# A change to a kernel

A Trainium2 kernel in raw Bass. Each change is traced through the code before it is run; then its result is given, and at the end why.

## The inputs

From the reference program:

~~~python
kernel_name = 'mk_perceiver_d2_seqx_r4_6875f8'
~~~

The reference program's inputs, by name, type and shape:

~~~text
x: float32 [2, 256, 256]
ctx_1024: float32 [2, 4096, 256]
L0_xattn_Wq: float32 [256, 512]
L0_xattn_Wk: float32 [256, 512]
L0_xattn_Wv: float32 [256, 512]
L0_xattn_Wo: float32 [512, 256]
L0_xattn_bo: float32 [256]
L0_attn_wq: float32 [256, 256]
L0_attn_wk: float32 [256, 256]
L0_attn_wv: float32 [256, 256]
L0_attn_wgq: float32 [256, 128]
L0_attn_wgk: float32 [256, 128]
L0_attn_wgv: float32 [256, 128]
L0_attn_r_out_w: float32 [128, 256]
L0_attn_gate_local_w: float32 [16, 16]
L0_attn_gate_remote_w: float32 [16, 16]
L0_attn_w_out: float32 [256, 256]
L0_ffn_gate_w: float32 [256, 8]
L0_ffn_w1: float32 [8, 256, 1024]
L0_ffn_b1: float32 [8, 1024]
L0_ffn_w2: float32 [8, 1024, 256]
L0_ffn_b2: float32 [8, 256]
L1_xattn_wq: float32 [256, 256]
L1_xattn_bq: float32 [256]
L1_xattn_wk: float32 [256, 256]
L1_xattn_bk: float32 [256]
L1_xattn_wv: float32 [256, 256]
L1_xattn_bv: float32 [256]
L1_xattn_wo: float32 [256, 256]
L1_xattn_bo: float32 [256]
L1_attn_w: float32 [256]
L1_attn_u: float32 [256]
L1_attn_mix_k: float32 [256]
L1_attn_mix_v: float32 [256]
L1_attn_mix_r: float32 [256]
L1_attn_Wk: float32 [256, 256]
L1_attn_Wv: float32 [256, 256]
L1_attn_Wr: float32 [256, 256]
L1_attn_Wo: float32 [256, 256]
L1_ffn_Wr: float32 [8, 256]
L1_ffn_W1: float32 [8, 256, 1024]
L1_ffn_W2: float32 [8, 1024, 256]
~~~

## The kernel

This version passes the check below. Parts that the changes do not touch are left out, as marked.

~~~python
import numpy as np
import concourse.bass as bass
from concourse import mybir
from contextlib import ExitStack
F32 = mybir.dt.float32
BF16 = mybir.dt.bfloat16
F32R = mybir.dt.float32r
U32 = mybir.dt.uint32
ALU = mybir.AluOpType
ACT = mybir.ActivationFunctionType
AX = mybir.AxisListType
B, S, D = 2, 256, 256
# ... lines 13 to 15 left out
CHUNK = 512
NCH = CTX // CHUNK
KT = CHUNK // 128
# ... lines 19 to 22 left out
UNITS = 4
CHUNKS = UNITS * NCH
LAG = NCH + 1
STEPS = CHUNKS + LAG
HPU0, HPU1 = 4, 8
TURNED = CHUNKS // 2
VRING = 10
ERING = LAG + 1
# ... lines 31 to 36 left out
def is_turned(g):
    return 0 <= g < CHUNKS and g // NCH % 2 == 0
def turned_up_to(g):
    return sum(is_turned(n) for n in range(g + 1))
def perceiver(nc, ins, out):
    ctx = ExitStack()
    with ctx:
# ... lines 44 to 63 left out
        def at(name, start, shape, dt=F32):
            return nc.alloc_sbuf_tensor_at(name, [128, *shape], dt, offset=base + 4 * start)
        arena = at("arena", 0, [20480])[:]
        q_hi, q_hh, q_lm = (at(f"q_{part}", 20480 + 4096 * n, [16, S], F32R) for n, part in enumerate(("hi", "hh", "lm")))
        c_hi, c_lo = (at(f"c_{part}", 32768 + 1024 * n, [2, CHUNK], F32R) for n, part in enumerate(("hi", "lo")))
        w_split = at("w_split", 34816, [4, 1024], F32R)
        wk_hi, wk_lo, wv_hi, wv_lo = (w_split[:, n, :].rearrange("p (f n) -> p f n", f=2) for n in range(4))
# ... lines 71 to 75 left out
        k0 = at("k0", 0, [LAG, HPU0, CHUNK], F32R)
        v0 = at("v0", 18432, [LAG, KT, 256])
        w0 = at("w0", 27648, [HPU0, CHUNK], F32R)
# ... lines 79 to 84 stand in the diff
        raw0 = at("raw0", 15360, [3, 2, 512])
        oT0 = qT
        wout0 = at("wout0", 34816, [4, D])
        c1 = [(at("c_hi1", 38912, [2, CHUNK], F32R), at("c_lo1", 43008, [2, CHUNK], F32R)), (c_hi, c_lo)]
        ef1 = at("ef1", 0, [ERING, 2, CHUNK], F32R)
        v1 = at("v1", 10240, [VRING, KT, 16, 17])
        st1 = at("st1", 21120, [4, CHUNK], F32R)
# ... lines 92 to 104 left out
        split_ctx = nc.dram_tensor("split_ctx", (B, NCH, 2, 128, 2 * CHUNK), F32).ap()
        bank = [ctx.enter_context(nc.psum_tensor(f"bank{i}", [128, 512], F32)) for i in (0, 1)]
        score = [ctx.enter_context(nc.psum_tensor(f"score{i}", [128, 1024], F32)) for i in range(2)]
# ... lines 108 to 115 left out
        set0 = phase("set0", "wk wv wq w0 whl qp q wo op res bias")
# ... lines 117 to 122 left out
            def n(self, key, count):
                return count + self.base[key]
# ... lines 125 to 133 left out
        CROSS = "ctx tr ch cl cw cr0 cr1 kp kh kl vp v ms red m mt mr md qh qs ql s p av st0 st1 st2 st3 acc accd d dc rd o ob"
        total0 = dict(ctx=16 * TURNED, tr=2 * TURNED, ch=2 * TURNED, cl=2 * TURNED, cw=32 * TURNED, cr0=16 * TURNED, cr1=16 * TURNED, kp=2 * CHUNKS, kh=2 * CHUNKS, kl=2 * CHUNKS,
                      vp=2 * CHUNKS, v=2 * CHUNKS, ms=8 * CHUNKS, red=8 * CHUNKS, m=UNITS, mt=UNITS, mr=UNITS, md=16 * UNITS,
# ... lines 137 to 139 left out
        a0 = Phase(cross_sems, {k: 0 for k in total0})
        a1 = Phase(cross_sems, total0)
        ln_counts = dict(var=1, std=1, xn=TT, tr=1, xT=2)
        ln_sems = {k: sem(f"ln_{k}") for k in ln_counts}
        LN = [Phase(ln_sems, {k: n * total for k, total in ln_counts.items()}) for n in range(6)]
# ... lines 145 to 151 stand in the diff
        def query_bank1(j):
            return score[0][:, 0:S] if j == 0 else mix[:, 0:S]
        def query_bank(j):
            return score[1][:, 512 * j:512 * j + S] if j < 2 else mix[:, 0:S]
        def values1(u, i):
# ... lines 157 to 162 stand in the diff
            if t // NCH % 2 == 0:
                return [(), (0, 1), (), (2, 3, 4, 5), (), (), (), ()], (4, 6), 3
            return [(), (0, 1), (), (2, 3), (4, 5), (), (), ()], (5, 7), 4
        def done0(t, use):
            kind, n = use[0], int(use[1:] or 0)
            if kind == "d":
                return ("dc", (t - LAG) // NCH) if t > LAG and (t - LAG) % NCH == 0 else None
            if kind == "m":
                return ("red", 8 * (t - 1) + n + 1) if LAG <= t <= CHUNKS else None
            if kind == "t":
                return ("cl", 2 * half_index(t + 1) + n + 1) if is_turned(t + 1) else None
            return ({"k": "kl", "v": "v"}[kind], 2 * t + n + 1) if 0 <= t < CHUNKS else None
        def done1(t, use):
            kind, n = use[0], int(use[1:])
            if kind == "m":
                return ("red", 16 * (t - 1) + n + 1) if LAG <= t <= CHUNKS else None
            if not 0 <= t < CHUNKS:
                return None
            if kind == "v":
# ... lines 182 to 191 stand in the diff
        def bank_of(a, t, use):
            return ring[place_of(a, t, use)]
        def freed(a, t, use):
            place, done = place_of(a, t, use), done0 if a is a0 else done1
            earlier = uses_of(a, t)[:uses_of(a, t).index(use)]
# ... lines 197 to 255 left out
        cm = once("cm", dict(a0="sp", a1="sp", b0="sp", b1="sp", h="pe", g="act", y="pe", yc="dve"), "lp t ex c xh xl pa pw pm pmc tr trc s res iota wr")
# ... lines 257 to 288 left out
        rw_y, rw_x = (at(f"rw_{k}", 3072 * n, [3, 2, B, S]) for n, k in enumerate("yx"))
        rw_k, rw_v, rw_uk, rw_sr, rw_no, rw_A, rw_A2, rw_B2, rw_num, rw_den, rw_out = (
            at(f"rw_{k}", 6144 + 1024 * n, [2, B, S]) for n, k in enumerate("k v uk sr no A A2 B2 num den out".split()))
        rw_o, rw_p, rw_q = (at(f"rw_{k}", 17408 + 1032 * n, [2, B, S + 1]) for n, k in enumerate("o p q".split()))
# ... lines 293 to 306 left out
        before = P[:, 3, 0:128]
        @program.sync
        def _(sp):
# ... lines 310 to 313 left out
            def cross0():
                a = a0
# ... lines 316 to 318 left out
                        sp.wait_ge(a["tr"], a.n("tr", 2 * half_index(g)))
                    sp.dma_start(c_in[:], chunks[half_index(g)]).then_inc(a["ctx"], 16)
                def store_split(g):
# ... lines 322 to 334 stand in the diff
                        sp.wait_ge(a["kl"], a.n("kl", 2 * g + 2))
                    if g:
                        sp.wait_ge(a["s"], a.n("s", 4 * (g - 1) + h + 1))
                    sp.dma_start(w0[0:64, h, :].bitcast(F32), k0[rows, g % LAG, h, :].bitcast(F32)).then_inc(a[f"st{h}"], 16)
                context(0)
                for n, w in ((1, "Wk"), (0, "Wq"), (2, "Wv")):
                    sp.dma_start(raw0[:, n, :, :], ins[f"L0_xattn_{w}"].rearrange("(f p) n -> p f n", p=128)).then_inc(set0[w.lower()], 16)
                sp.dma_start(row[0:1, 0:D], ins["L0_xattn_bo"].rearrange("(a n) -> a n", a=1)).then_inc(set0["bias"], 16)
                context(1)
# ... lines 344 to 349 stand in the diff
                    if is_turned(t + 2):
# ... lines 351 to 357 stand in the diff
                        sp.dma_start(wout0[:], ins["L0_xattn_Wo"].rearrange("(k p) n -> p k n", p=128)).then_inc(set0["wo"], 16)
                        attention_weights()
            def load_split1(g):
                a, (u, i) = a1, divmod(g, NCH)
                if g >= 2:
                    before_u, before_i = divmod(g - 2, NCH)
                    if before_u % 2 == 0:
                        sp.wait_ge(a["vp"], a.n("vp", values1(before_u, before_i) + 2))
                    else:
                        sp.wait_ge(a["kp"], a.n("kp", g - 1))
                for part in range(2):
                    sp.dma_start(c1[g % 2][part][:].rearrange("p f n -> p (f n)").bitcast(F32), split_ctx[u // 2, i, part]).then_inc(a[f"cr{g % 2}"], 16)
            def weights1():
                for n, w in enumerate(("w", "u", "mix_k", "mix_v", "mix_r")):
                    for f in range(2):
                        sp.dma_start(rw_vec[:, n, f:f + 1], ins[f"L1_attn_{w}"][128 * f:128 * f + 128].rearrange("(p a) -> p a", a=1)).then_inc(rw["w"], 16)
                for n, w in enumerate(("wq", "wk", "wv")):
                    sp.dma_start(nat1[:, n, :, :], ins[f"L1_xattn_{w}"].rearrange("(o p) n -> p o n", p=128)).then_inc(set1["w"], 16)
                sp.dma_start(wo_nat[:], ins["L1_xattn_wo"].rearrange("(o p) n -> p o n", p=128)).then_inc(set1["w"], 16)
                sp.wait_ge(a0["cw"], a0.n("cw", 32 * TURNED))
                load_split1(0)
                sp.dma_start(row[0:1, 0:D], ins["L1_xattn_bo"].rearrange("(a n) -> a n", a=1)).then_inc(set1["bias"], 16)
                for n, w in enumerate(("bq", "bk")):
# ... lines 381 to 389 left out
            def cross1():
                stage_free(3)
                for g in range(1, CHUNKS):
                    load_split1(g)
                    if g == LAG:
                        sp.wait_ge(set1["wop"], 2)
                        for n, w in enumerate(("Wk", "Wv", "Wr", "Wo")):
                            sp.dma_start(rw_nat[:, n], ins[f"L1_attn_{w}"].rearrange("(o p) n -> p o n", p=128)).then_inc(rw["w"], 16)
            def attention_weights():
                for n, w in enumerate(("wq", "wk", "wv")):
                    sp.dma_start(la_wqkv[:, n], ins[f"L0_attn_{w}"].rearrange("(f p) n -> p f n", p=128)).then_inc(la["w"], 16)
                for n, w in enumerate(("wgq", "wgk", "wgv")):
# ... lines 402 to 407 left out
                for n, w in enumerate(("gate_local_w", "gate_remote_w")):
# ... lines 409 to 459 left out
        def _(pool):
# ... lines 461 to 514 left out
            def cross1():
# ... lines 516 to 518 left out
                pool.memset(v1[:, :, :, :, 16:17], 1.0).then_inc(set1["ones"], 1)
                pool.wait_ge(set1["ones"], 1)
                def queries(u):
                    if u >= 2:
                        pool.wait_ge(a["s"], a.n("s", 8 * NCH * (u - 1)))
                    for k in range(4):
                        pool.wait_ge(a["qh"], a.n("qh", 8 * u + 2 * k + 2))
                        for block in (0, 2):
                            if u or k or block:
                                pool.wait_ge(a["qs"], a.n("qs", 8 * u + 2 * k + block // 2))
                            pool.tensor_copy(qs1[32 * block:32 * block + 32, u % 2, 2 * k:2 * k + 2, :],
                                             masked_queries1(u)[32 * k:32 * k + 32, 2 * k:2 * k + 2, :].bitcast(F32)).then_inc(a["qs"], 1)
                    pool.wait_ge(a["qs"], a.n("qs", 8 * u + 8))
                def stage_keys(g, k):
# ... lines 533 to 537 left out
                    for block, part in ((0, 0), (1, 0), (2, 1)):
                        pool.tensor_copy(st1[32 * block:32 * block + 32, k, :], ef1[rows, g % ERING, part, :].bitcast(F32)).then_inc(a[f"st{k}"], 16)
# ... lines 540 to 548 left out
                queries(0)
                high_queries(1)
                for g in range(CHUNKS):
                    if g % NCH == 2 and g // NCH + 1 < UNITS:
                        queries(g // NCH + 1)
# ... lines 554 to 618 left out
        def _(act):
# ... lines 620 to 628 left out
            def turned(n):
                ln = LN[n]
                act.wait_ge(ln["tr"], ln.n("tr", 1))
                act.activation(xnT[:, 0, :], bank[0][:], ACT.Copy).then_inc(ln["xT"], 1)
            def layer_norm(n):
                deviation(n)
                turned(n)
            def context_high(g, f):
                a = a0
# ... lines 638 to 644 stand in the diff
                for f in range(2):
                    context_high(0, f)
                act.wait_ge(set0["wk"], 16)
                act.activation(wk_hi, raw0[:, 1, :, :], ACT.Copy).then_inc(set0["w0"], 1)
                turned(0)
                act.wait_ge(set0["wv"], 16)
                act.activation(wv_hi, raw0[:, 2, :, :], ACT.Copy).then_inc(set0["w0"], 1)
            def cross0():
                a = a0
                def weights_of(u):
                    return unit_of(u)[1]
                def scaled_queries(j):
                    b, n = divmod(j, 4)
                    act.wait_ge(set0["qp"], j + 1)
                    act.activation(qT[:, n, S * b:S * b + S], query_bank(j), ACT.Copy, scale=64 ** -0.5).then_inc(set0["q"], 1)
                def queries(u, h):
                    b, half = unit_of(u)
                    rows = slice(64 * (h % 2), 64 * (h % 2) + 64)
                    act.wait_ge(set0["q"], min(2 * u + 2, 8))
                    if u == 3 and h == 0:
                        act.wait_ge(a["s"], a.n("s", 4 * NCH))
                    for dst in (slice(0, 64), slice(64, 128)):
                        act.activation(qh0[dst, u % 3, h, :], qT[rows, 2 * half + h // 2, S * b:S * b + S], ACT.Copy).then_inc(a["qh"], 1)
# ... lines 668 to 676 left out
                def keys(g, n):
                    src = bank_of(a, g, f"k{n}")
                    act.wait_ge(a["kp"], a.n("kp", 2 * g + n + 1))
                    act.activation(k0[0:64, g % LAG, 2 * n, :], src[0:64], ACT.Copy)
                    act.activation(k0[64:128, g % LAG, 2 * n + 1, :], src[64:128], ACT.Copy).then_inc(a["kh"], 1)
                def values(g, n):
                    act.wait_ge(a["vp"], a.n("vp", 2 * g + n + 1))
                    act.activation(v0[:, g % LAG, 2 * n:2 * n + 2, :].rearrange("p k d -> p (k d)"), bank_of(a, g, f"v{n}")[:],
                                   ACT.Copy).then_inc(a["v"], 1)
                def shift_row(u):
                    if u:
                        act.wait_ge(a["md"], a.n("md", 16 * u))
                    act.wait_ge(a["mt"], a.n("mt", u + 1))
                    act.activation(shift[0:8, :], score[1][0:8, 0:128], ACT.Copy).then_inc(a["mr"], 1)
                    act.wait_ge(a["mr"], a.n("mr", u + 1))
                    act.dma_start(ql0[64:65, u % 2, :, :].rearrange("a h q -> a (h q)").bitcast(F32), shift[0:8, :].bitcast(F32)).then_inc(a["md"], 16)
                def mixed(u):
                    b, half = unit_of(u)
                    act.wait_ge(a["av"], a.n("av", 2 * NCH * (u + 1)))
                    act.activation(oT0[:, 2 * half:2 * half + 2, S * b:S * b + S], mix[:].rearrange("p (n q) -> p n q", n=2),
                                   ACT.Copy).then_inc(a["ob"], 1)
                def sums(u):
                    act.wait_ge(a["d"], a.n("d", u + 1))
                    if u:
                        act.wait_ge(a["o"], a.n("o", u))
# ... lines 702 to 713 stand in the diff
                        for h in range(HPU0):
                            weights(g, h)
                    if t < CHUNKS:
                        for n in range(2):
                            keys(t, n)
                    if 1 <= t <= 6:
                        scaled_queries(t + 1)
                    if t % NCH == 0 and 0 < t <= CHUNKS:
# ... lines 722 to 733 stand in the diff
                act.activation(shift[0:1, 0:1], ones[0:1, 0:1], ACT.Sqrt)
                for n in range(3):
                    act.wait_ge(set1["wT"], n + 1)
                    pt = score[n // 2][:, 512 * (n % 2):512 * (n % 2) + 512]
                    if n == 2:
                        act.activation(wqT1[:], pt.rearrange("p (f n) -> p f n", f=2), ACT.Copy).then_inc(set1["wTc"], 1)
                    else:
                        hi = (wk_hi, wv_hi)[n]
                        act.activation(hi[:, :, 0:256], pt.rearrange("p (f n) -> p f n", f=2), ACT.Copy).then_inc(set1["w0"], 1)
            def cross1():
# ... lines 744 to 751 left out
                def keys(g):
                    half = unit_of(g // NCH)[1]
                    act.wait_ge(a["kp"], a.n("kp", g + 1))
                    act.activation(ef1[:, g % ERING, 0, :], bank_of(a, g, "k0")[:], ACT.Identity, bias=bias[:, 2 + half:3 + half]).then_inc(a["kh"], 1)
                def values(u, i, n):
                    count = values1(u, i) + n + 1
                    act.wait_ge(a["vp"], a.n("vp", count))
                    act.activation(v1[:, (NCH * (u // 2) + i) % VRING, 2 * n:2 * n + 2, :, 0:16],
                                   bank_of(a, NCH * u + i, f"v{n}")[:].rearrange("p (k h d) -> p k h d", k=2, h=16), ACT.Copy).then_inc(a["v"], 1)
                def shift_row(u):
                    if u:
                        act.wait_ge(a["md"], a.n("md", 16 * u))
                    act.wait_ge(a["mt"], a.n("mt", u + 1))
                    act.activation(shift[0:16, :], score[1][0:16, 0:128], ACT.Copy).then_inc(a["mr"], 1)
                    act.wait_ge(a["mr"], a.n("mr", u + 1))
                    act.dma_start(qs1[96:97, u % 2, :, :].rearrange("a h q -> a (h q)").bitcast(F32), shift[0:16, :].bitcast(F32)).then_inc(a["md"], 16)
                def mixed(u):
                    b, half = unit_of(u)
                    act.wait_ge(a["av"], a.n("av", 8 * NCH * (u + 1)))
                    act.activation(oT1[:, 2 * half:2 * half + 2, S * b:S * b + S], mix[:].rearrange("p (n q) -> p n q", n=2),
                                   ACT.Copy).then_inc(a["ob"], 1)
                def sums(u):
# ... lines 774 to 776 left out
                    act.activation(den1[:], score[1][:, 0:512].rearrange("p (n q) -> p n q", n=2), ACT.Copy).then_inc(a["dc"], 1)
                for t in range(STEPS):
                    g = t - LAG
                    u, i = divmod(t, NCH)
                    if g < 0:
                        keys(t)
                        if u % 2 == 0:
                            values(u, i, 0)
                            values(u, i, 1)
                        if t in (4, 5):
                            act.wait_ge(set1["wop"], t - 3)
                            act.activation(wout1[:, 2 * (t - 4):2 * (t - 4) + 2, :], mix[:].rearrange("p (k n) -> p k n", k=2), ACT.Copy).then_inc(set1["wTc"], 1)
                        if t == NCH:
                            shift_row(0)
# ... lines 791 to 796 left out
                    for n in range(8):
                        weights(g, n)
                        if t < CHUNKS:
                            if n == slots_of(t)[2] and (i or u % 2 == 0):
                                keys(t)
                            if i and n in (5, 7) and u % 2 == 0:
                                values(u, i, n // 2 - 2)
                    if i == 0:
                        if t <= CHUNKS:
                            shift_row(u - 1)
# ... lines 807 to 810 left out
                        if t < CHUNKS and u % 2 == 0:
                            values(u, i, 0)
                            values(u, i, 1)
            def local_attention():
                act.wait_ge(la["pd"], 1)
                for f in range(2):
                    act.wait_ge(la["pj"], 2 * f + 1)
                    act.activation(la_QT[:, f, :], score[f][:, 0:TOK], ACT.Copy).then_inc(la["pa"], 1)
                    act.wait_ge(la["pj"], 2 * f + 2)
                    act.activation(la_KT[:, f, WIN:], score[f][:, TOK:2 * TOK], ACT.Copy).then_inc(la["pa"], 1)
                    act.wait_ge(la["pa"], 3 * f + 1)
                    act.activation(la_Qm[:, 4 * f, :, 0, :], la_QT[:, f, :].rearrange("p (n q) -> p n q", q=WIN), ACT.Copy, scale=la_maskq[:, 0:1]).then_inc(la["pa"], 1)
                act.wait_ge(la["pj"], 5)
                act.activation(la_GQT[:], bank[2][:], ACT.Copy).then_inc(la["pa"], 1)
                act.wait_ge(la["gp"], 1)
                act.activation(la_gate[:], bank[3][:, 384:512].rearrange("p (n w a) -> p n w a", w=2, a=PAIRS), ACT.Sigmoid).then_inc(la["ga"], 1)
                for n in range(2):
                    act.wait_ge(la["pv"], 3 + n)
                    act.activation(la_V[:, 4 + 2 * n:6 + 2 * n, :, 0:HD], bank[2 + n][:].rearrange("p (w h d) -> p w h d", w=2, d=HD), ACT.Copy).then_inc(la["pa"], 1)
                def exponentials(n):
# ... lines 831 to 834 left out
                    for k in range(PAIRS):
                        part = la_S[:, n % 3, 128 * k:128 * k + 128]
                        last = act.activation(part, part, ACT.Exp, bias=la_m[:, n % 3, k:k + 1])
                    last.then_inc(la["e"], 1)
                def turned_context(n):
# ... lines 840 to 843 left out
                    act.activation(la_cT[:, blk // 2 % 2, :, WIN * (blk % 2):WIN * (blk % 2) + WIN],
                                   bank[1][:, 128 * (blk % 2):128 * (blk % 2) + 128].rearrange("p (r q) -> p r q", r=2), ACT.Copy).then_inc(la["ctc"], 1)
                exponentials(0)
                for n in range(len(LA_UNITS)):
# ... lines 848 to 851 left out
                    for k in range(2):
                        act.wait_ge(la["tr"], 2 * n + k + 1)
                        act.activation(la_PT[:, n % 2, 512 * k:512 * k + 512], bank[2 + k][:], ACT.Copy).then_inc(la["pt"], 1)
# ... lines 855 to 857 left out
            def dense_mixture():
                def high_w1(e):
                    act.wait_ge(em["w"], em.n("w", 16 * e + 16))
                    act.wait_ge(em["h"], em.n("h", FM * e))
                    act.activation(w1_hi, w1raw, ACT.Copy).then_inc(em["w1h"], 1)
                def expert(e, last=False):
                    for m in range(FM):
# ... lines 865 to 867 left out
                        if m == 1:
                            act.wait_ge(em["w2"], em.n("w2", 16 * e + 16))
                            act.wait_ge(em["y"], em.n("y", TT * e))
                            act.activation(w2_hi, w2raw, ACT.Copy).then_inc(em["w2h"], 1)
# ... lines 872 to 882 left out
            def rwkv():
# ... lines 884 to 887 left out
                for n in range(3):
                    for f in range(2):
                        act.activation(rw_y[:, n, f, :, 1:S], xt[:, f, :, 0:S - 1], ACT.Copy, scale=rw_rest[:, n, f:f + 1]).then_inc(rw["y"], 1)
                for m in range(2):
                    act.wait_ge(rw["pj"], m + 1)
                    act.activation(rw_k[:, m].rearrange("p b t -> p (b t)"), score[0][:, 512 * m:512 * m + 512], ACT.Copy).then_inc(rw["kv"], 1)
                    act.activation(rw_uk[:, m].rearrange("p b t -> p (b t)"), score[0][:, 512 * m:512 * m + 512], ACT.Identity, bias=rw_vec[:, 1, m:m + 1]).then_inc(rw["kv"], 1)
                for m in range(2):
                    act.wait_ge(rw["pj"], m + 3)
                    act.activation(rw_v[:, m].rearrange("p b t -> p (b t)"), score[1][:, 512 * m:512 * m + 512], ACT.Copy).then_inc(rw["kv"], 1)
# ... lines 898 to 907 left out
            def chunk_mixture():
                act.wait_ge(LN[5]["xn"], LN[5].n("xn", TT))
                act.activation(xn_hi, xn, ACT.Copy).then_inc(cm["xh"], 1)
                act.wait_ge(cm["t"], cm.n("t", 1))
                act.activation(tw[:, 1, :], tw[:, 0, :], ACT.Exp).then_inc(cm["ex"], 1)
                for n in range(4):
                    act.wait_ge(cm["pm"], cm.n("pm", n + 1))
                    act.activation(permT[:, n // 2, 512 * (n % 2):512 * (n % 2) + 512], score[n // 2][:, 512 * (n % 2):512 * (n % 2) + 512],
                                   ACT.Copy).then_inc(cm["pmc"], 1)
# ... lines 917 to 952 left out
        def _(pe):
# ... lines 954 to 961 left out
            def turn(g, f):
                a = a0
                if f == 0:
                    pe.wait_ge(a["ctx"], a.n("ctx", 16 * half_index(g) + 16))
                dst = place_free(a, g - 1, f"t{f}")
                for k in range(KT):
                    last = nc.tensor.transpose(dst[:, 128 * k:128 * k + 128], c_in[:, k, 128 * f:128 * f + 128], ident[:])
                last.then_inc(a["tr"], 1)
            def place_free(a, t, use):
                before_it = freed(a, t, use)
                if before_it:
                    pe.wait_ge(a[before_it[0]], a.n(*before_it))
                return bank_of(a, t, use)
            def three(dst, pairs):
                for n, (l, r) in enumerate(pairs):
                    last = mm(dst, l, r, start=(n == 0), stop=(n == len(pairs) - 1))
                return last
            def project(dst, cols_of_k, hi, lo, wk):
                (k_hi, k_lo), cols = wk, cols_of_k
                return three(dst, [(w[:, f, cols], v[:, f, :]) for f in range(2) for w, v in ((k_hi, hi), (k_hi, lo), (k_lo, hi))])
            def project_values(dst, k, hi, lo, cols):
                keys = slice(128 * k, 128 * k + 128)
                return three(dst, [(v[:, f, keys], w[:, f, cols]) for f in range(2) for v, w in ((hi, wv_hi), (hi, wv_lo), (lo, wv_hi))])
# ... lines 985 to 989 left out
            def cross0():
                a = a0
                def scores(g, h):
# ... lines 993 to 1001 left out
                    for k in range(KT):
                        o, keys = score[h % 2][:, S * k:S * k + S], slice(128 * k, 128 * k + 128)
                        mm(o, k0[:, g % LAG, h, keys], qh0[:, u % 3, h, :], start=True, stop=False)
                        last = mm(o, w0[0:65, h, keys], ql0[0:65, u % 2, h, :], start=False, stop=True)
                    last.then_inc(a["s"], 1)
                def maxima(g, h):
# ... lines 1008 to 1012 left out
                    early = g + 1 < LAG
                    if early and 4 * g + h >= 2:
                        pe.wait_ge(a["red"], a.n("red", 8 * g + 2 * h - 2))
                    for q in range(2):
                        dst = score[h % 2][:, 512 * q:512 * q + 512] if early else place_free(a, g + 1, f"m{2 * h + q}")[:]
                        mm(dst, qh0[:, u % 3, h, 128 * q:128 * q + 128], k0[:, g % LAG, h, :], start=True, stop=True).then_inc(a["ms"], 1)
                def mixture(g, n):
                    u, i = divmod(g, NCH)
                    if i == 0 and n == 0:
                        if u == 0:
                            pe.wait_ge(set0["q"], 8)
# ... lines 1024 to 1027 left out
                    for k in range(KT):
                        for j in range(2):
                            h = 2 * n + j
                            last = mm(mix[64 * j:64 * j + 64, S * n:S * n + S], v0[:, g % LAG, k, 64 * h:64 * h + 64],
                                      P[:, h, S * k:S * k + S], start=False, stop=False, skip_group_check=True, tile_position=(0, 64 * j))
                    last.then_inc(a["av"], 1)
                def keys(g, n):
                    half = unit_of(g // NCH)[1]
                    if n == 0 and is_turned(g):
                        pe.wait_ge(a["cl"], a.n("cl", 2 * half_index(g) + 2))
                    elif n == 0:
# ... lines 1039 to 1050 stand in the diff
                    if u:
                        pe.wait_ge(a["p"], a.n("p", 4 * NCH * u))
                    nc.tensor.transpose(score[1][0:8, 0:128], mneg[:, 0:8], ident[:]).then_inc(a["mt"], 1)
                def sums(u):
# ... lines 1055 to 1057 left out
                    dst = place_free(a, NCH * (u + 1) + LAG, "d")
                    for h in range(HPU0):
                        n, j = divmod(h, 2)
                        for k in range(2):
                            last = mm(dst[64 * j:64 * j + 64, S * n:S * n + S], ones[:, 0:64], sum0[:, h, S * k:S * k + S],
                                      start=(k == 0), stop=(k == 1), tile_position=(0, 64 * j))
                    last.then_inc(a["d"], 1)
                def queries(j):
                    b, n = divmod(j, 4)
                    if j > 2:
                        pe.wait_ge(set0["q"], j)
                    for f in range(2):
                        last = mm(query_bank(j), raw0[:, 0, f, 128 * n:128 * n + 128], xnT[:, f, S * b:S * b + S], start=(f == 0), stop=(f == 1))
                    last.then_inc(set0["qp"], 1)
                pe.wait_ge(set0["whl"], 1)
                for t in range(STEPS):
                    g = t - LAG
                    if t == 1:
                        pe.wait_ge(set0["q"], 2)
                    if g > 0 and g % NCH == 0:
                        sums(g // NCH - 1)
                    for h in range(HPU0):
                        if g >= 0:
                            scores(g, h)
                        if 1 <= t <= CHUNKS:
                            maxima(t - 1, h)
# ... lines 1084 to 1091 stand in the diff
                            keys(t, 1)
                        if t % NCH == 0 and t <= CHUNKS:
                            shift_row(t // NCH - 1)
                        mixture(g, 0)
                        mixture(g, 1)
                    if t == 0:
                        pe.wait_ge(set0["wq"], 16)
                        pe.wait_ge(LN[0]["xT"], LN[0].n("xT", 2))
                        queries(0)
# ... lines 1101 to 1112 stand in the diff
                pe.wait_ge(set0["bias"], 16)
                output(set0, a, oT0, wout0, sums)
            def output(setup, a, oT, wout, sums):
# ... lines 1116 to 1150 left out
            def cross1():
                a = a1
                def queries(j):
                    b, n = divmod(j, 2)
                    if j >= 2:
                        pe.wait_ge(set1["q"], j)
                    for f in range(2):
                        last = mm(query_bank1(j), wqT1[:, f, 128 * n:128 * n + 128], xnT[:, f, S * b:S * b + S], start=(f == 0), stop=(f == 1))
                    last.then_inc(set1["qp"], 1)
# ... lines 1160 to 1187 left out
                def maxima(g, h):
# ... lines 1189 to 1193 left out
                    early = g + 1 < LAG
                    if early and 8 * g + h >= 2:
                        pe.wait_ge(a["red"], a.n("red", 16 * g + 2 * h - 2))
                    for q in range(2):
                        dst = score[h % 2][:, 512 * q:512 * q + 512] if early else place_free(a, g + 1, f"m{2 * h + q}")[:]
                        mm(dst, masked_queries1(u)[:, h, 128 * q:128 * q + 128], ef1[:, g % ERING, 0, :], start=True, stop=True).then_inc(a["ms"], 1)
                def mixture(g, blocks):
                    u, i = divmod(g, NCH)
                    for n in blocks:
# ... lines 1203 to 1211 left out
                        for j in range(4):
                            h = 8 * (u % 2) + 4 * quad + j
                            last = mm(mix[32 * j:32 * j + 17, S * quad:S * quad + S], v1[:, (NCH * (u // 2) + i) % VRING, k, h, :],
# ... lines 1215 to 1217 left out
                def keys(g, products=range(6)):
                    half, (hi, lo) = unit_of(g // NCH)[1], c1[g % 2]
                    cols = slice(128 * half, 128 * half + 128)
                    for k in products:
                        f, (w, c) = k // 3, ((wk_hi, hi), (wk_hi, lo), (wk_lo, hi))[k % 3]
                        if k == 0:
                            pe.wait_ge(a[f"cr{g % 2}"], a.n(f"cr{g % 2}", 32 * (g // 2) + 32))
                            place_free(a, g, "k0")
                        last = mm(bank_of(a, g, "k0")[:], w[:, f, cols], c[:, f, :], start=(k == 0), stop=(k == 5))
                        if k == 5:
                            last.then_inc(a["kp"], 1)
                def values(g, n):
                    dst = place_free(a, g, f"v{n}")
                    for k in (2 * n, 2 * n + 1):
                        last = project_values(dst[:, 256 * (k % 2):256 * (k % 2) + 256], k, *c1[g % 2], slice(0, 256))
                    last.then_inc(a["vp"], 1)
                def shift_row(u):
                    pe.wait_ge(a["m"], a.n("m", u + 1))
                    if u:
                        pe.wait_ge(a["p"], a.n("p", 8 * NCH * u))
                    nc.tensor.transpose(score[1][0:16, 0:128], mneg[:, 0:16], ident[:]).then_inc(a["mt"], 1)
# ... lines 1239 to 1315 left out
            def local_attention():
                pe.wait_ge(la["w"], 432)
                pe.wait_ge(LN[1]["xT"], LN[1].n("xT", 2))
                def project(dst, pairs):
                    for k, (l, r) in enumerate(pairs):
                        last = mm(dst, l, r, start=(k == 0), stop=(k == len(pairs) - 1))
                    return last
                def values(n):
                    if n == 2:
                        pe.wait_ge(la["ga"], 1)
                    for k in range(2):
                        w = 2 * n + k
                        if w:
                            last = project(bank[n][:, 256 * k:256 * k + 256],
                                           [(xnT[:, f, WIN * (w - 1):WIN * (w + 1)], la_wqkv[:, 2, f, :]) for f in range(2)])
                        else:
                            for r in range(2):
                                for f in range(2):
                                    mm(bank[0][64 * r:64 * r + 64, 0:256], xnT[:, f, 0:WIN], la_wqkv[:, 2, f, :], start=(f == 0), stop=(f == 1), tile_position=(0, 64 * r))
                    last.then_inc(la["pv"], 1)
# ... lines 1336 to 1344 left out
                def scores(n):
                    kind, k = LA_UNITS[n]
                    dst = score[n % 2]
# ... lines 1348 to 1358 left out
                def turn(n):
                    pe.wait_ge(la["e"], n + 1)
                    for k in range(2):
                        if n:
                            pe.wait_ge(la["pt"], 2 * n - 1 + k)
                        else:
                            pe.wait_ge(la["pa"], 8 + k)
                        for j in range(4):
                            last = nc.tensor.transpose(bank[2 + k][:, 128 * j:128 * j + 128],
                                                       la_S[:, n % 3, 512 * k + 128 * j:512 * k + 128 * j + 128], ident[:])
                        last.then_inc(la["tr"], 1)
# ... lines 1370 to 1417 left out
                for f in range(2):
                    for w in range(2):
                        project(score[f][:, TOK * w:TOK * w + TOK], [(la_wqkv[:, w, k, 128 * f:128 * f + 128], xnT[:, k, :]) for k in range(2)]).then_inc(la["pj"], 1)
                project(bank[2][:], [(la_wg[:, 0, f, :], xnT[:, f, :]) for f in range(2)]).then_inc(la["pj"], 1)
# ... lines 1422 to 1493 left out
            def rwkv():
                pe.wait_ge(LN[4]["xT"], LN[4].n("xT", 2))
                for n in range(3):
                    for f in range(2):
                        pe.wait_ge(rw["mx"], 2 * n + f + 2)
                        for m in range(2):
                            dst = (score[0][:, 512 * m:512 * m + 512], score[1][:, 512 * m:512 * m + 512], bank[2 + m][:])[n]
# ... lines 1501 to 1512 left out
            def chunk_mixture():
# ... lines 1514 to 1525 left out
                for t in range(TT):
                    pe.wait_ge(cm["pa"], cm.n("pa", t + 1))
                    for n in range(4):
                        f, half = n // 2, n % 2
                        for part in (xn_hi, xn_lo):
                            last = mm(score[f][:, 512 * half:512 * half + 512], part[:, t, 128 * f:128 * f + 128],
                                      PA[:, t, 512 * half:512 * half + 512], start=(t == 0 and part is xn_hi),
                                      stop=(t == TT - 1 and part is xn_lo))
# ... lines 1534 to 1580 left out
            turn(0, 0)
            turn(0, 1)
# ... lines 1583 to 1603 left out
        def _(dve):
# ... lines 1605 to 1628 left out
                v.tensor_copy(xnT[:, 1, :], bank[1][:]).then_inc(ln["xT"], 1)
                dve.wait_ge(ln["xT"], ln.n("xT", 2))
            def layer_norm(n):
# ... lines 1632 to 1638 stand in the diff
                dve.wait_ge(a["ms"], a.n("ms", per_chunk * g + 2 * h + 2))
                v.tensor_reduce(mx[:, 0, g, 2 * h:2 * h + 2], score[h % 2][:].rearrange("p (q k) -> p q k", q=2), AX.X, ALU.max).then_inc(a["red"], 2)
            def low_weights(setup, n, lo, src, hi):
                dve.wait_ge(setup["w0"], n + 1)
                v.tensor_tensor(lo, src, hi.bitcast(F32), ALU.subtract).then_inc(setup["whl"], 1)
# ... lines 1644 to 1659 left out
            def cross0():
                a = a0
                def reduce(g, h):
                    u, i = divmod(g, NCH)
                    for q in range(2):
                        n = 2 * h + q
                        dve.wait_ge(a["ms"], a.n("ms", 8 * g + n + 1))
                        v.tensor_reduce(mx0[:, u % 2, i, n:n + 1], bank_of(a, g + 1, f"m{n}")[:], AX.X, ALU.max).then_inc(a["red"], 1)
# ... lines 1668 to 1672 left out
                def low_keys(g, n):
                    src = bank_of(a, g, f"k{n}")
                    dve.wait_ge(a["kh"], a.n("kh", 2 * g + n + 1))
                    v.tensor_tensor(k0[64:128, g % LAG, 2 * n, :], src[0:64], k0[0:64, g % LAG, 2 * n, :].bitcast(F32), ALU.subtract)
                    v.tensor_tensor(k0[0:64, g % LAG, 2 * n + 1, :], src[64:128], k0[64:128, g % LAG, 2 * n + 1, :].bitcast(F32),
                                    ALU.subtract).then_inc(a["kl"], 1)
                def low_queries(u, h):
                    b, half = unit_of(u)
                    rows = slice(64 * (h % 2), 64 * (h % 2) + 64)
# ... lines 1682 to 1704 left out
                        dve.wait_ge(a["accd"], a.n("accd", 2 * g + 1))
                        v.tensor_tensor(sum0[:, 3, :], sum0[:, 3, :], high, ALU.add).then_inc(a["accd"], 1)
                def context_of(g):
# ... lines 1708 to 1715 stand in the diff
                    for h in range(HPU0):
                        if LAG <= t <= CHUNKS:
# ... lines 1718 to 1728 stand in the diff
                        divide(a, g // NCH - 1, oT0, den0[:]).then_inc(a["o"], 1)
                    if g == CHUNKS - 1:
                        for h in (1, 2, 3):
                            last_sums(h)
                    elif g >= 0:
                        sums(g)
                    if is_turned(t + 1):
# ... lines 1736 to 1741 left out
                residual(set0)
# ... lines 1743 to 1746 left out
            def weights1():
                for n, (lo, hi) in enumerate(((wk_lo, wk_hi), (wv_lo, wv_hi))):
                    low_weights(set1, n, lo[:, :, 0:256], score[0][:, 512 * n:512 * n + 512].rearrange("p (f n) -> p f n", f=2), hi[:, :, 0:256])
            def cross1():
                a = a1
                def scaled_queries(j):
                    b, n = divmod(j, 2)
                    dve.wait_ge(set1["qp"], j + 1)
                    v.tensor_scalar(qT1[:, n, S * b:S * b + S], query_bank1(j), bias[:, n:n + 1], 16 ** -0.5, ALU.add, ALU.mult).then_inc(set1["q"], 1)
# ... lines 1756 to 1760 left out
                def low_queries(u, h):
                    b, half = unit_of(u)
                    rows = slice(32 * (h // 2), 32 * (h // 2) + 32)
# ... lines 1764 to 1768 left out
                def reduce(g, h):
                    u, i = divmod(g, NCH)
                    for q in range(2):
                        n = 2 * h + q
                        dve.wait_ge(a["ms"], a.n("ms", 16 * g + n + 1))
                        v.tensor_reduce(mx1[:, u % 2, i, n:n + 1], bank_of(a, g + 1, f"m{n}")[:], AX.X, ALU.max).then_inc(a["red"], 1)
# ... lines 1775 to 1779 left out
                def low_keys(g):
                    half = unit_of(g // NCH)[1]
                    dve.wait_ge(a["kh"], a.n("kh", g + 1))
                    v.scalar_tensor_tensor(out=ef1[:, g % ERING, 1, :], in0=bank_of(a, g, "k0")[:], scalar=bias[:, 2 + half:3 + half],
# ... lines 1784 to 1791 left out
                def finish_part(u, part, h):
                    b, half = unit_of(u)
                    den = den1[:].rearrange("p n q -> p (n q)")
                    if part == 1:
# ... lines 1796 to 1801 left out
                    if part == 2 and h % 4 == 1:
# ... lines 1803 to 1807 left out
                    if part == 3 and h % 4 == 1:
# ... lines 1809 to 1813 left out
                scaled_queries(0)
                high_queries(0)
                for t in range(STEPS):
                    g = t - LAG
                    u, i = divmod(t, NCH)
                    for h in range(HPU1):
                        if LAG <= t <= CHUNKS:
                            reduce(t - 1, h)
                        if 1 <= t < LAG:
                            reduce_early(a, mx1, 16, t - 1, h)
                        if (t < LAG and h == 1) or ((i or u % 2 == 0) and LAG <= t < CHUNKS and h == slots_of(t)[2] + 1):
# ... lines 1825 to 1827 left out
                    if 1 <= t <= 3:
                        scaled_queries(t)
# ... lines 1830 to 2147 left out
~~~

## The check

Each version is built for the chip and then run in the instruction-level simulator with its race detector on. The run must end, and the outputs must be finite and agree with the reference within bounds. A version can fail by a data race, a semaphore race, a deadlock, NaN or inf, wrong values, a read of memory that it has not written, or a refusal by the build. The simulator fills memory that was never written with NaN and refuses most reads of bytes that still belong to an earlier tile. The race detector takes semaphore waits and drains, with what follows from them, as order. Queue order serves between TensorE's matmuls and transposes, except in the row-tile case below; on another engine it does not order a compute instruction's write after an earlier compute instruction's read, whatever the distance. It also counts as data races, when nothing orders them, two engines on one PSUM bank and 32-partition quadrant, reads included; two matmuls from different row tiles of one tiling mode into one bank and quadrant; and two Pool instructions in which different Q7 cores both read or both write the same 16 partitions, the cores being counted from each operand's start partition. A wait on an engine's compute instruction covers its earlier compute instructions. Most reads of SBUF or PSUM bytes last written under another tensor's name are refused, padding included.

## Change 1, to the kernel above

~~~diff
--- before.py
+++ after.py
@@ -79,6 +79,7 @@
         sum0 = at("sum0", 29696, [HPU0, 512])
         qh0 = at("qh0", 31744, [3, HPU0, S], F32R)
         c_hi0, c_lo0 = c0 = [at(f"c_{part}0", 41984 + 1024 * n, [2, CHUNK], F32R) for n, part in enumerate(("hi", "lo"))]
+        c_first = [at(f"c_first_{part}", 46080 + 1024 * n, [2, CHUNK], F32R) for n, part in enumerate(("hi", "lo"))]
         ql0 = at("ql0", 48128, [2, HPU0, S], F32R)
         den0 = at("den0", 50176, [2, S])
         mx0 = at("mx0", 50688, [2, NCH, 8])
@@ -145,7 +146,9 @@
         ring = (bank[0], bank[2], bank[3])
         mix = bank[1]
         order0 = ["d", *(f"m{n}" for n in range(8)), "k0", "k1", "v0", "v1", "t0", "t1"]
+        opening0 = ["k0", "k1", "t0", "t1", "v0", "v1"]
         place0 = {use: n % 3 for n, use in enumerate(order0)}
+        opening_place0 = {use: (n + 1) % 3 for n, use in enumerate(opening0)}
         order1 = [*(f"m{n}" for n in range(16)), "k0", "v0", "v1"]
         def output_bank(n):
             return bank[2 + n][:, 0:D] if n < 2 else score[0][:, 512 * (n - 2):512 * (n - 2) + D]
@@ -157,6 +160,8 @@
             return 2 * (NCH * (u // 2) + i)
         def masked_queries1(u):
             return qm1[:] if u % 2 == 0 else qm1b[:, :, 256:512]
+        def split0(g):
+            return c_first if g <= NCH and g % 2 == 0 else c0
         def slots_of(t):
             if t >= CHUNKS or t % (2 * NCH) == NCH:
                 return [()] * 8, (4, 6), 3
@@ -182,10 +187,12 @@
                 return ("v", values1(t // NCH, t % NCH) + n + 1) if t // NCH % 2 == 0 else None
             return ("kl", t + 1)
         def uses_of(a, t):
-            return order0 if a is a0 else order1
+            if a is a0:
+                return opening0 if 0 <= t < NCH else order0
+            return order1
         def place_of(a, t, use):
             if a is a0:
-                return place0[use]
+                return (opening_place0 if 0 <= t < NCH else place0)[use]
             if use[0] == "m":
                 return 1 + int(use[1:]) % 2
             return 0 if t >= LAG else {"k0": 0, "v0": 1, "v1": 2}[use]
@@ -322,13 +329,13 @@
                     u, i = divmod(g, NCH)
                     sp.wait_ge(a["cl"], a.n("cl", 2 * half_index(g) + 2))
                     for part in range(2):
-                        sp.dma_start(split_ctx[u // 2, i, part], c0[part][:].rearrange("p f n -> p (f n)").bitcast(F32)).then_inc(a["cw"], 16)
+                        sp.dma_start(split_ctx[u // 2, i, part], split0(g)[part][:].rearrange("p f n -> p (f n)").bitcast(F32)).then_inc(a["cw"], 16)
                 def load_split(g):
                     u, i = divmod(g, NCH)
-                    sp.wait_ge(a["vp"], a.n("vp", 2 * g))
+                    sp.wait_ge(a["vp"], a.n("vp", 2 * (g if g > NCH + 1 else g - 1)))
                     sp.wait_ge(a["cw"], a.n("cw", 32 * turned_up_to(g)))
                     for part in range(2):
-                        sp.dma_start(c0[part][:].rearrange("p f n -> p (f n)").bitcast(F32), split_ctx[u // 2, i, part]).then_inc(a[f"cr{g % 2}"], 16)
+                        sp.dma_start(split0(g)[part][:].rearrange("p f n -> p (f n)").bitcast(F32), split_ctx[u // 2, i, part]).then_inc(a[f"cr{g % 2}"], 16)
                 def stage_keys(g, h):
                     rows = slice(64 * (h % 2), 64 * (h % 2) + 64)
                     if h == 0:
@@ -344,6 +351,8 @@
                 store_split(0)
                 for t in range(STEPS):
                     g = t - LAG + 1
+                    if t == NCH:
+                        load_split(t + 1)
                     if 0 <= g < CHUNKS:
                         for h in range(HPU0):
                             stage_keys(g, h)
@@ -351,7 +360,7 @@
                         context(t + 2)
                     if is_turned(t + 1):
                         store_split(t + 1)
-                    if t + 1 < CHUNKS and not is_turned(t + 1):
+                    if t + 1 < CHUNKS and not is_turned(t + 1) and t != NCH:
                         load_split(t + 1)
                     if t == CHUNKS:
                         sp.wait_ge(a["vp"], a.n("vp", 2 * CHUNKS))
@@ -638,7 +647,7 @@
                 act.wait_ge(a["tr"], a.n("tr", 2 * half_index(g) + f + 1))
                 if f == 0 and is_turned(g - 1):
                     act.wait_ge(a["cw"], a.n("cw", 32 * turned_up_to(g - 1)))
-                act.activation(c_hi0[:, f, :], bank_of(a, g - 1, f"t{f}")[:], ACT.Copy).then_inc(a["ch"], 1)
+                act.activation(split0(g)[0][:, f, :], bank_of(a, g - 1, f"t{f}")[:], ACT.Copy).then_inc(a["ch"], 1)
             def weights0():
                 act.activation(bias[:, 0:TT], ones[:, 0:TT], ACT.Sqrt)
                 deviation(0)
@@ -702,12 +711,6 @@
                     act.activation(den0[:], bank[0][:].rearrange("p (n q) -> p n q", n=2), ACT.Copy).then_inc(a["dc"], 1)
                 for t in range(STEPS):
                     g = t - LAG
-                    if t == 1:
-                        scaled_queries(0)
-                        scaled_queries(1)
-                        act.wait_ge(set0["q"], 2)
-                        for h in range(HPU0):
-                            queries(0, h)
                     if g > 0 and g % NCH == 0:
                         sums(g // NCH - 1)
                     if g >= 0:
@@ -722,12 +725,27 @@
                         shift_row(t // NCH - 1)
                     if g >= 0 and g % NCH == NCH - 1:
                         mixed(g // NCH)
-                    if t < CHUNKS:
+                    if t == 0:
+                        scaled_queries(0)
+                        scaled_queries(1)
+                        queries(0, 0)
+                    if t < NCH:
+                        if is_turned(t + 1):
+                            for f in range(2):
+                                context_high(t + 1, f)
+                        values(t, 0)
+                        if t == 0:
+                            queries(0, 1)
+                        values(t, 1)
+                        if t == 0:
+                            queries(0, 2)
+                            queries(0, 3)
+                    elif t < CHUNKS:
                         for n in range(2):
                             values(t, n)
-                    if is_turned(t + 1):
-                        for f in range(2):
-                            context_high(t + 1, f)
+                        if is_turned(t + 1):
+                            for f in range(2):
+                                context_high(t + 1, f)
                     if t % NCH in (2, 3, 4, 5) and t // NCH + 1 < UNITS:
                         queries(t // NCH + 1, t % NCH - 2)
             def weights1():
@@ -1039,12 +1057,12 @@
                         pe.wait_ge(a[f"cr{g % 2}"], a.n(f"cr{g % 2}", 32 * (half_index(g) // 2) + 32))
                     dst = place_free(a, g, f"k{n}")
                     tile = 128 * (2 * half + n)
-                    project(dst[:], slice(tile, tile + 128), *c0, (wk_hi, wk_lo)).then_inc(a["kp"], 1)
+                    project(dst[:], slice(tile, tile + 128), *split0(g), (wk_hi, wk_lo)).then_inc(a["kp"], 1)
                 def values(g, n):
                     half = unit_of(g // NCH)[1]
                     dst = place_free(a, g, f"v{n}")
                     for k in (2 * n, 2 * n + 1):
-                        last = project_values(dst[:, 256 * (k % 2):256 * (k % 2) + 256], k, *c0, slice(256 * half, 256 * half + 256))
+                        last = project_values(dst[:, 256 * (k % 2):256 * (k % 2) + 256], k, *split0(g), slice(256 * half, 256 * half + 256))
                     last.then_inc(a["vp"], 1)
                 def shift_row(u):
                     pe.wait_ge(a["m"], a.n("m", u + 1))
@@ -1084,8 +1102,6 @@
                         if g < 0 and h:
                             if h < 3:
                                 keys(t, h - 1)
-                            if h == 3 and t == NCH:
-                                shift_row(0)
                     if g >= 0:
                         if t < CHUNKS:
                             keys(t, 0)
@@ -1101,12 +1117,17 @@
                         queries(1)
                     if 1 <= t <= 6:
                         queries(t + 1)
+                    if t < NCH and is_turned(t + 1):
+                        turn(t + 1, 0)
+                        turn(t + 1, 1)
                     if t < CHUNKS:
                         if t == 0:
                             pe.wait_ge(set0["whl"], 2)
                         values(t, 0)
+                        if t == NCH:
+                            shift_row(0)
                         values(t, 1)
-                    if is_turned(t + 1):
+                    if t >= NCH and is_turned(t + 1):
                         turn(t + 1, 0)
                         turn(t + 1, 1)
                 pe.wait_ge(set0["wo"], 16)
@@ -1632,7 +1653,7 @@
                 normalise(n)
                 turned(n)
             def context_low(g, f):
-                a, (hi, lo) = a0, c0
+                a, (hi, lo) = a0, split0(g)
                 dve.wait_ge(a["ch"], a.n("ch", 2 * half_index(g) + f + 1))
                 v.tensor_tensor(lo[:, f, :], bank_of(a, g - 1, f"t{f}")[:], hi[:, f, :].bitcast(F32), ALU.subtract).then_inc(a["cl"], 1)
             def reduce_early(a, mx, per_chunk, g, h):
@@ -1708,8 +1729,8 @@
                     for f in range(2):
                         context_low(g, f)
                 context_of(0)
+                low_weights(set0, 0, wk_lo, raw0[:, 1, :, :], wk_hi)
                 turned(0)
-                low_weights(set0, 0, wk_lo, raw0[:, 1, :, :], wk_hi)
                 low_weights(set0, 1, wv_lo, raw0[:, 2, :, :], wv_hi)
                 for t in range(STEPS):
                     g = t - LAG
@@ -1718,11 +1739,11 @@
                             reduce(t - 1, h)
                         if 1 <= t < LAG:
                             reduce_early(a, mx0, 8, t - 1, h)
-                        if t < LAG and h in (1, 2):
+                        if t < NCH and h in (1, 2):
                             low_keys(t, h - 1)
                     if t % NCH == 0 and 0 < t <= CHUNKS:
                         maximum(t // NCH - 1)
-                    if LAG <= t < CHUNKS:
+                    if NCH <= t < CHUNKS:
                         low_keys(t, 0)
                         low_keys(t, 1)
                     if g > 0 and g % NCH == 0:
~~~

### Trace

**Step 1, the hunks in order.**
- `c_first`: two F32R tiles at words 46080 and 47104, 1024 words each, ending at 48128 where `ql0` starts.
- `opening0`/`opening_place0`: a new bank order for 0 <= t < NCH.
- `split0(g)`: `c_first` for even g up to NCH, else `c0`.
- `uses_of`, `place_of`: select the opening table.
- SP: `store_split` and `load_split` use `split0`; the `vp` wait is one chunk looser up to g = NCH+1; `load_split(NCH+1)` moves ahead of `stage_keys`.
- ACT: `context_high` uses `split0`; the first queries move from t = 1 to t = 0; `context_high(t+1)` precedes `values(t)` for t < NCH.
- PE: `keys` and `values` use `split0`; `shift_row(0)` sits between `values(8,0)` and `values(8,1)`; early turns precede values.
- DVE: `context_low` uses `split0`; `low_weights(0)` precedes `turned(0)`; `low_keys(8)` follows `maximum(0)`.

**Step 2, constants.** `k0` is LAG*4*512 words from 0, and `v0` starts at 18432. This gives LAG = 9, NCH = 8, CHUNKS = 32. Turned chunks are 0..7 and 16..23. The ring is (bank0, bank2, bank3).
- Opening places: k0→bank2, k1→bank3, t0→bank0, t1→bank2, v0→bank3, v1→bank0.
- order0: k0→bank0, k1→bank2, v0→bank3, v1→bank0, t0→bank2, t1→bank3.

**Step 3, does the opening order match PE issue?** At t < 8, PE issues keys 0 and 1 in the h loop, then queries, then `turn(t+1,0)`, `turn(t+1,1)`, `values(t,0)`, `values(t,1)`. That is the order of `opening0`. At t = 8 it is keys, then values, as in order0.

**Step 4, bank reuse, first trip.** The tail of `freed` is left out; it is taken as the latest earlier use of the place whose `done` is set.
- t = 0: k0 on bank2 waits `cl` 1 (turn(0,0), t = -1). k1 on bank3 waits `cl` 2.
- t0 on bank0 has no earlier ring use, yet LN[0] used bank0 for its transpose. PE waits `LN[0]["xT"]` 2 before `queries(0)`, which precedes `turn(1,0)`, so ACT's copy of bank0 is complete.
- t1 on bank2 waits `kl` 1; v0 on bank3 waits `kl` 2; v1 on bank0 waits `cl` 3.

The keys at t = 0 no longer touch bank0. This matters because `whl` 1 now comes before DVE's `turned(0)` and no longer implies `xT`.

**Step 5, middle and boundary.**
- t = 3: k0 waits `cl` 8 (turn(3,1)). k1 waits `v` 5. t0 waits `v` 6. t1 and v0 wait `kl` 7 and 8. v1 waits `cl` 9. Each names that bank's last reader.
- t = 7: chunk 8 is not turned, so the t uses give None; v1 falls back to `v` 14.
- t = 8: k0 on bank0 needs `v` 16, k1 on bank2 needs `kl` 15, v0 on bank3 needs `v` 15, v1 on bank0 needs `kl` 17.
- t = 9: m0, m1, m2 need `kl` 18, `v` 17, `v` 18.

No bank has two engines at once: `low_keys` waits `kh` and `context_low` waits `ch`.

**Step 6, could the early phase deadlock?** `values(t,1)` needs `context_low(t+1,0)`, which needs `context_high(t+1,0)`. ACT issues that before `values(t,0)`, so ACT is not waiting on values first. `context_high(1)` waits `cw` 32 from `store_split(0)`, issued before the SP loop. In general it waits for store t, issued in SP trip t-1 behind `context(t+1)`, which needs only turn(t). There is no cycle there.

At t = 0, ACT runs `scaled_queries(0)` and `(1)` after its keys; PE's `queries(0)`, `queries(1)` come after only `wq` and `xT`. `queries(0,1)` to `(0,3)` are interleaved with values. DVE's unit-0 `low_queries` would cycle if it waited for `qh` ahead of `context_of(1)`. The printed DVE loop holds no such call before `if is_turned(t + 1):`; its calls lie in the omitted lines there or later. On the printed order the cycle does not form, though those six lines are not visible.

**Step 7, t = 8 order.** DVE does `reduce_early(7,0..3)`, `maximum(0)`, then `low_keys(8)`. PE issues `maxima(7,h)` and the keys without needing `kl` 17, then `values(8,0)`, `shift_row(0)` on `m` 1, and `values(8,1)` on `kl` 17. ACT does the keys, `shift_row(0)` on `mt` 1, then values. Every wait has its producer earlier. `shift_row` overwrites score[1] only after `maximum(0)`, hence after the reductions.

**Step 8, c buffers while turned.** For t + 1 < NCH, `context_high(t+1)` overwrites the buffer of chunk t-1. Its `tr` wait is on `turn(t+1)`, queued on PE behind `values(t-1)`. The PSUM page of the Trainium skill states that matmuls complete in program order. Stores through t are covered by `cw` 32*(t+1). `context_low` waits `ch`, which follows both waits. For t + 1 < NCH, PE meanwhile reads chunk t in the other tile. Could `cw` be met by a later store? Store t+1 waits `cl` of t+1, which follows this ACT wait, so no.

**Step 9, loads at the switch.** `load_split(8)` (SP trip 7) waits `vp` 14 and `cw` 256: values(6) and all eight stores are done, and `c_first` last held chunk 6. `load_split(9)` (trip 8) waits `vp` 16: values(7) is done, and `c0` last held 7. `load_split(10)` keeps `vp` 20 and writes `c0` after values(9). Keys 8 and 9 wait `cr0` 32 and `cr1` 32; chunk 10's increment to `cr0` follows `vp` 20. The counts hold, and SP's stage_keys are not needed by values(7), so moving the load does not block.

**Step 10, who else owns 46080..48128?** The relevant allocations are partly left out. The 4096-word gap from 44032 to 48128 exactly fits `P` ([4, 1024]), so `c_first` may be its h = 2, 3. If so, the first P write is `weights(0,2)` at t = 9, gated on `s` of scores(0,2), queued on PE after values(8), the last reader of `c_first`. The `g <= NCH` bound suits this. The other writers and the stores are ordered through `cl`, `cr0` and `cw`, and P is rewritten before it is read. Another early resident there cannot be excluded from the printed lines.

**Step 11, moved low_weights.** `low_weights(set0,0)` waits `w0` 1; ACT raises it after the context_high pair and before its `turned(0)`. It needs `ch`/`tr` progress only. DVE's `context_of(0)` does not depend on it, and both `whl` counts keep their order.

**Step 12, operands and query order.** `c_first` has the dtype and shape of `c0`, so ACT, DVE, PE and DMA operands stay legal. `queries(0,h)` still waits `q` 2 and increments `qh` in h order. PE's t = 1 wait on `q` 2 still protects score[1] from `maxima(0,1)`.

**Step 13, weighing.** No failure follows from the printed lines. The riskiest new access is the refill of `c_first` by `load_split(8)`, closed by `sp.wait_ge(a["vp"], a.n("vp", 2 * (g if g > NCH + 1 else g - 1)))` with the `cw` wait. Residual risk is the unseen owner of words 46080..48128 and the omitted DVE tail. The forecast is a pass.

Verdict before the run: it passes the check (chance of passing: 85 in 100).

### Result

The version passed the check. It also gave the right result on a Trainium2 chip.

## Why change 1 passed

A near version failed with a data race:

~~~text
PsumBankConflict: PSUM bank conflict (core 0): PE WRITE(bank0) and the earlier Activation READ(bank0) both use PSUM bank 0, partitions 0-31, and nothing orders them: the earlier instruction is Activation instruction #4 and engine PE is only synchronized with Activation instructions through #2.
Prior Instruction I-2386 : ACT Activation wait:S[x_tr]>=2 out=[dt.float32r@c_first_hi_67_set+512:[[1024, 128], [1, 512]]] in=[dt.float32@bank0_set:[[512, 128], [1, 512]], 0, 1, 0] func=ActivationFunctionType.Copy  update:S[x_ch]++1
[cut]
~~~

From that version to this one:

~~~diff
--- before.py
+++ after.py
@@ -148,5 +148,6 @@
         order0 = ["d", *(f"m{n}" for n in range(8)), "k0", "k1", "v0", "v1", "t0", "t1"]
         opening0 = ["k0", "k1", "t0", "t1", "v0", "v1"]
-        place0, opening_place0 = ({use: n % 3 for n, use in enumerate(order)} for order in (order0, opening0))
+        place0 = {use: n % 3 for n, use in enumerate(order0)}
+        opening_place0 = {use: (n + 1) % 3 for n, use in enumerate(opening0)}
         order1 = [*(f"m{n}" for n in range(16)), "k0", "v0", "v1"]
         def output_bank(n):
@@ -188,9 +189,9 @@
         def uses_of(a, t):
             if a is a0:
-                return order0 if t >= NCH else opening0
+                return opening0 if 0 <= t < NCH else order0
             return order1
         def place_of(a, t, use):
             if a is a0:
-                return place0[use] if t >= NCH else opening_place0[use]
+                return (opening_place0 if 0 <= t < NCH else place0)[use]
             if use[0] == "m":
                 return 1 + int(use[1:]) % 2
~~~

Deciding rule, from the check and the skill's PSUM page: two engines must not touch one bank and 32-partition quadrant unordered, reads included.

The weak place is bank 0 at start-up, which layer norm also uses: ACT copies it into `xnT` in `turned`. The near version placed the opening transposes, t = -1, by `opening0` with `n % 3`: `t1` went to place 0, which is bank0. The message's ACT read of bank0, writing `c_first_hi` +512 after `x_tr` >= 2, is `context_high(0, 1)`. The PE writer is unnamed; likely it is layer norm's transpose, whose lines are left out. `keys(0, 0)` is not it: it waits for `cl` 2, which follows that read through `ch`.

`return (opening_place0 if 0 <= t < NCH else place0)[use]` puts t = -1 back on order0's places, so `t0` and `t1` take bank2 and bank3. The kernel before the change used that table too.

The `(n + 1) % 3` shift closes a second risk. With `n % 3`, `k0` at t = 0 takes bank0, while `whl` 1 now precedes DVE's `turned(0)` and no longer implies layer norm's read is done. With the shift, bank0 is first reused by `turn(1, 0)`, issued after PE's wait for `LN[0]["xT"]` 2. That version alone was not run.

The trace in hindsight. The forecast was right. Step 4 decided most of it: it puts the t = -1 transposes outside bank0, says the keys at t = 0 avoid it, which matters because `whl` 1 no longer implies `xT`, and closes `turn(1,0)` with the `xT` wait. It never tests `turn(0,1)` against layer norm's transpose, the likely near fault.

Step 11 is false in "It needs `ch`/`tr` progress only": ACT also waits for `set0["wk"]` 16 before the increment of `w0`. Bank places and semaphore values in steps 2 to 9 recount correctly.

Step 4 assumed the tail of `freed`; step 6 rested on unseen DVE lines, step 10 on a guessed place for `P`. For the simulated run, the pass settles the doubts of steps 6 and 10; the chip gave the right result.

To carry over. When a rotation of PSUM banks gets a special opening table, check which table the work issued before its first index uses, and check each bank against start-up code outside the rotation, such as layer norm's transposes here.
